# A change to a kernel

A Trainium2 kernel in raw Bass. Each change is traced through the code before it is run; then its result is given, and at the end why.

## The inputs

From the reference program:

~~~python
kernel_name = 'mk_macaron_d1_jaxref_r4_7f045b'
~~~

The reference program's inputs, by name, type and shape:

~~~text
L0_attn_hidden: float32 [8, 1024, 256]
L0_attn_Wk: float32 [64, 256]
L0_attn_Wv: float32 [64, 256]
L0_attn_Wq: float32 [64, 256]
L0_attn_Wo: float32 [256, 64]
L0_attn_ckw: float32 [64, 4]
L0_attn_ckb: float32 [64]
L0_attn_cvw: float32 [64, 4]
L0_attn_cvb: float32 [64]
L0_attn_cqw: float32 [64, 4]
L0_attn_cqb: float32 [64]
L0_attn_mW1: float32 [64, 64]
L0_attn_mW2: float32 [64, 64]
L0_attn_aW: float32 [64, 256]
L0_attn_ab: float32 [64]
L0_attn_eW: float32 [64, 256]
L0_attn_eb: float32 [64]
L0_attn_tW: float32 [64, 256]
L0_attn_tb: float32 [64]
L0_attn_norm_g: float32 [256]
L0_attn_gW: float32 [256, 256]
L0_attn_gb: float32 [256]
L0_ffn_gate_w: float32 [256, 8]
L0_ffn_w1: float32 [8, 256, 1024]
L0_ffn_w2: float32 [8, 1024, 256]
~~~

## The kernel

This version passes the check below. Parts that the changes do not touch are left out, as marked.

~~~python
from contextlib import ExitStack
import concourse.bass as bass
from concourse import mybir
F32 = mybir.dt.float32
F32R = mybir.dt.float32r
BF16 = mybir.dt.bfloat16
I32 = mybir.dt.int32
ALU = mybir.AluOpType
ACT = mybir.ActivationFunctionType
AX = mybir.AxisListType
P = 128
B, S, H = 8, 1024, 256
D = 64
CH = 128
# ... lines 15 to 17 left out
KH = H // P
E, F, CAP = 8, 1024, 320
SLOTS = E * CAP
ST = SLOTS // P
PAIRS = E // 2
PT = ST // PAIRS
TURNS = (PT + 1) // 2
KF = F // P
# ... lines 26 to 28 left out
TAPS = 4
# ... lines 30 to 39 left out
class Router:
    def __init__(self, nc, sems, ctx, ps, t, name, tiles, blocks):
        def sb(n, shape, dt=F32):
            return ctx.enter_context(nc.sbuf_tensor(f"{name}_{n}", shape, dt))
# ... lines 44 to 117 left out
    def hots(self, dve, q):
        v, t, n = self.nc.vector, self.t, self.tiles
        hot, rows, pairs, shape = self.col_hot, self.row_hot, n // 2, [P, n // 2, ST, 2]
# ... lines 121 to 192 left out
        def sb(n, unit, dt):
            shape = [P, KH, F] if unit[0] == "up" else [P, KF, H]
            return ctx.enter_context(nc.sbuf_tensor(f"{name}_{n}_{unit[0]}{unit[1]}", shape, dt))
        self.nc, self.t, self.rows_dram, self.passes_before = nc, t, rows_dram, passes_before
        self.rows = t["rows"]
# ... lines 198 to 231 left out
def experts(nc, sems, ctx, ps, t, name, weights, result_dram, x_copy=None, copied=None, later=None, spent=None):
    def sem(n):
        return sems[n]
    def sb(n, shape, dt=F32):
        return ctx.enter_context(nc.sbuf_tensor(f"{name}_{n}", shape, dt))
    UP, DOWN = Weights.UNITS[0:2], Weights.UNITS[2:4]
    rows, gathered, before = weights.rows, weights.gathered, weights.passes_before * PAIRS
# ... lines 239 to 282 left out
    with nc.Block() as block:
        @block.sync
        def _(sp):
# ... lines 286 to 301 left out
            if later:
                for u in UP:
                    sp.wait_ge(weights.low_done[u], PAIRS * KF)
                for dst, src in later.loads:
                    sp.dma_start(dst, src).then_inc(later.loaded, 16)
# ... lines 307 to 309 left out
        def _(pool):
            def power_of(nth, n):
                pool.wait_ge(var_done, nth + 1)
                nc.gpsimd.tensor_tensor(rstd[:, n], var_eps[:, n], t["minus_half"][:, n], ALU.pow).then_inc(rstd_done, 1)
# ... lines 314 to 344 left out
        def _(dve):
# ... lines 346 to 369 left out
            def split_turned(g, i):
                dve.wait_ge(turned_copied, TURNS * g + i + 1)
                n = slice(TILES[i].start * P, TILES[i].stop * P)
                v.tensor_tensor(normedT_low[:, :, n], normedT[:, :, n], normedT_high[:, :, n].bitcast(F32),
                                ALU.subtract).then_inc(turned_split, 1)
# ... lines 375 to 464 left out
        def _(act):
# ... lines 466 to 475 left out
            def turned_tiles(g, i, first):
# ... lines 477 to 480 left out
                src = ps[:, i % 2, 0:KH * (n.stop - n.start)].rearrange("p (k c) -> p k c", k=KH)
                s.copy(normedT[:, :, n], src)
                s.copy(normedT_high[:, :, n], src).then_inc(turned_copied, 1)
# ... lines 484 to 486 left out
            def relu(g, i, f, first):
# ... lines 488 to 490 left out
                src = ps[:, 2 + (KF * i + f) % 3, :]
                s.activation(shared[i][:, f, :], src[:, SHARED[i]], ACT.Relu).then_inc(shared_done, 1)
                s.activation(hidden_high[i][:, f, :], src[:, WHOLE[i]], ACT.Relu).then_inc(relu_done, 1)
# ... lines 494 to 522 left out
        def _(pe):
            mm = nc.tensor.matmul
# ... lines 525 to 609 left out
def first_route(nc, sems, moe, ctx, ps, t, xT_dram, weights, x_copy, x_copied):
    def sem(n):
        return sems[n]
    def sb(n, shape, dt=F32):
        return ctx.enter_context(nc.sbuf_tensor(f"first_{n}", shape, dt))
# ... lines 615 to 628 left out
    with nc.Block() as block:
# ... lines 630 to 642 left out
        def _(act):
            for dst, src in loads:
                act.dma_start(dst, src).then_inc(consts, 16)
            for i in range(GROUPS):
# ... lines 647 to 649 left out
                nc.scalar.copy(along[i % 2][:].rearrange("p h c -> p (h c)"), ps[:, i % 2, 0:2 * P]).then_inc(copied, 1)
# ... lines 651 to 656 left out
        def _(dve):
            v = nc.vector
            v.memset(t["gate_c"][:], 0.0).then_inc(prepared, 1)
            v.memset(t["minus_half"][:], -0.5).then_inc(prepared, 1)
# ... lines 661 to 679 left out
        def _(pe):
            mm = nc.tensor.matmul
# ... lines 682 to 695 left out
                    last = nc.tensor.transpose(ps[:, 4 + i // 2, at * P:(at + 1) * P], along[i % 2][:, h, :], t["ident"][:])
# ... lines 697 to 713 left out
class AttentionInputs:
    def __init__(self, nc, ctx, sems, t, d):
        def sb(n, shape):
            return ctx.enter_context(nc.sbuf_tensor(f"att_{n}", shape, F32))
        stage, start, gate, x2T = (t["raw"][u][:].rearrange("p k n -> p (k n)") for u in Weights.UNITS)
        cols = KH * (3 * P + H + D)
        self.conv_kv, self.conv_q = sb("conv_kv", [P, TAPS + 1]), sb("conv_q", [P, TAPS + 1])
        self.b_ae, self.b_gt, self.w_o, self.mean = sb("b_ae", [P, 1]), sb("b_gt", [P, H + D]), sb("w_o", [P, H]), sb("mean", [P, P])
        self.one_fold, self.fold_low = sb("fold", [P, D]), sb("fold_low", [P, D])
        self.read_w = sb("read_w", [P, B, P])
        self.w_high, self.w_low = (ctx.enter_context(nc.sbuf_tensor(f"att_w_{n}", [P, KH, 3 * P + H + D], F32R))
                                   for n in ("high", "low"))
        self.w = stage[:, 0:cols].rearrange("p (k n) -> p k n", k=KH)
# ... lines 727 to 733 stand in the diff
        self.folded, self.rounded = sems["folded"], sems["rounded"]
        self.x_loaded, self.x_loaded_late = sems["x_loaded"], sems["x_loaded_late"]
        self.loaded = sems["consts"]
        self.loads = [
            (self.w, d["w_x"].rearrange("(k p) n -> p k n", p=P)), (self.w_o[0:D, :], d["w_o"]), (self.w_o[D:P, :], d["w_o"]),
# ... lines 739 to 746 stand in the diff
        dve.wait_ge(self.loaded, 16 * len(self.loads))
        w_gate = self.w[:, :, 3 * P:3 * P + H]
        v.tensor_tensor(w_gate, w_gate, bc(self.norm_g.unsqueeze(1), [P, KH, H]), ALU.mult).then_inc(self.folded, 1)
        v.tensor_tensor(self.b_gt[:, 0:H], self.b_gt[:, 0:H], self.norm_g, ALU.mult).then_inc(self.folded, 1)
    def round_high(self, act):
        act.wait_ge(self.folded, 2)
        self.nc.scalar.copy(self.w_high[:], self.w).then_inc(self.rounded, 1)
# ... lines 754 to 757 left out
    def load_first(self, sp):
        x = self.x1.rearrange("(b c t) h -> c t b h", b=B, t=CH)[0:1, :, :, :].rearrange("o t b h -> t (o b) h")
        for n, done in ((slice(0, B // 2), self.x_loaded), (slice(B // 2, B), self.x_loaded_late)):
            sp.dma_start(self.x_norm[:, n, :], x[:, n, :]).then_inc(done, 16)
def memory_attention(nc, sems, moe, ctx, ps, t, x_dram, out_dram, given):
    def sem(n):
        return sems[n]
    def sb(n, shape, dt=F32):
        return ctx.enter_context(nc.sbuf_tensor(f"att_{n}", shape, dt))
    def two(n, shape):
        return [sb(f"{n}{i}", shape) for i in range(2)]
    HALF = B // 2
    HW = HALF * CH
    w_high, w_low, w_o, mean, x_norm, x_res = (
        given.w_high, given.w_low, given.w_o, given.mean, given.x_norm, given.x_res)
    KV_COLS, QQ_COLS, AE_COLS, GT_COLS = slice(0, P), slice(P, 2 * P), slice(2 * P, 3 * P), slice(3 * P, 3 * P + H + D)
    conv_kv, conv_q, b_ae, b_gt = given.conv_kv, given.conv_q, given.b_ae, given.b_gt
    fold, fold_low = given.one_fold, given.fold_low
# ... lines 776 to 778 left out
    raw_kv, raw_q = sb("raw_kv", [P, B, TAPS - 1 + CH]), sb("raw_q", [P, B, TAPS - 1 + CH])
    keep, eta = sb("keep", [P, B, CH]), sb("eta", [P, B, CH])
    mom = sb("mom", [P, B, CH])
    sig_ae = mom[:].rearrange("p b n -> p (b n)")
    carry = sb("carry", [P, B, CH])
# ... lines 784 to 797 stand in the diff
    dpre, grad_w1, grad_w2 = sb("dpre", [P, B, D]), sb("grad_w1", [P, B, D]), sb("grad_w2", [P, B, D])
# ... lines 799 to 801 left out
    hid2, hid2_ab = (sb(n, [P, B, CH]) for n in ("hid2", "hid2_ab"))
    P2 = hid2
    retrieved = sb("retrieved", [P, HALF, CH])
    o_sq = squares[:].rearrange("p a b n -> p (a b n)")[:, 0:HALF * H].rearrange("p (b n) -> p b n", n=H)
    o_sum, o_mean, o_rs = sb("o_sum", [P, B]), sb("o_mean", [P, B]), sb("o_rs", [P, B])
    x2T = given.x2T
    along = sb("along", [P, 2, P])
    unread = sb("unread", [P, 1])
# ... lines 810 to 816 left out
    kv_conv, q_conv, halo_kv, halo_q = sem("kv_conv"), sem("q_conv"), sem("halo_kv"), sem("halo_q")
# ... lines 818 to 820 left out
    gate_made, gate_read = sem("gate_made"), sem("gate_read")
    t_abs, t_exp, t_ln, t_soft, t_sum, theta_ready = (sem(n) for n in ("t_abs", "t_exp", "t_ln", "t_soft", "t_sum", "theta_ready"))
    k_turned, k_squared, km_ready, knorm_ready = (sem(n) for n in ("k_turned", "k_squared", "km_ready", "knorm_ready"))
    qk_made, p1_ready = sem("qk_made"), sem("p1_ready")
    pre_made, bend_ready, hid_ready, tmp_ready, slope_ready = (sem(n) for n in ("pre_made", "bend_ready", "hid_ready", "tmp_ready", "slope_ready"))
# ... lines 826 to 830 left out
    state_made, state_copied, state_turned, w2_copied, gram_made, gram_copied = (
        sem(n) for n in ("state_made", "state_copied", "state_turned", "w2_copied", "gram_made", "gram_copied"))
    o_made, o_squared, o_meaned, o_rs_ready, gated_ready = (sem(n) for n in ("o_made", "o_squared", "o_meaned", "o_rs_ready", "gated_ready"))
    res_loaded, x2_ready, x2_stored, x2_turned, x2_turned_copied = (
        sem(n) for n in ("res_loaded", "x2_ready", "x2_stored", "x2_turned", "x2_turned_copied"))
    lg_made, lg_along, lg_turned, lg_read = sem("lg_made"), sem("lg_along"), sem("lg_turned"), sem("lg_read")
    x2_late = sem("x2_late")
    b_halved = sem("b_halved")
    half_b_ae = sb("half_b_ae", [P, 1])
    x_normed_late = sem("x_normed_late")
    x_v = x_dram.rearrange("(b c t) h -> c t b h", b=B, t=CH)
    out_v = out_dram.rearrange("(b c t) h -> c t b h", b=B, t=CH)
    def step_of(a, c):
        return a[bass.ds(c, 1), :, :, :].rearrange("o t b h -> t (o b) h")
    loads = given.loads
    A, BB, C, DD = (ps[:, 2 * i:2 * i + 2, :] for i in range(4))
# ... lines 847 to 852 stand in the diff
    with nc.Block() as block:
# ... lines 854 to 874 left out
        def _(pool):
            g = nc.gpsimd
            def prep(c, very_first):
                pool.wait_ge(ab_ready, c + 1)
                pool.wait_ge(q_conv, TAPS * c + TAPS)
                if not very_first:
                    pool.wait_ge(pre2_made, c)
                g.tensor_tensor(QAB[:], Q[:], AB[:], ALU.mult).then_inc(qab_ready, 1)
                g.tensor_tensor(MIX[:, :, 0:D], bc(fold[:].unsqueeze(1), [P, B, D]),
                                bc(AB[:, :, CH - 1:CH], [P, B, D]), ALU.mult).then_inc(mix_ready, 1)
                g.tensor_tensor(MIX[:, :, D:P], bc(fold_low[:].unsqueeze(1), [P, B, D]),
                                bc(carry[:, :, CH - 1:CH], [P, B, D]), ALU.mult).then_inc(mix_ready, 1)
            def hidden(c, par, first):
                pool.wait_ge(ends_ready, c + 1)
                pool.wait_ge(hid_ready, c + 1)
                if not first:
                    pool.wait_ge(state_made, c)
                g.tensor_tensor(hid_m[:], bc(hid[:].unsqueeze(2), [P, B, 2, D]),
                                bc(ENDS[par][:].unsqueeze(3), [P, B, 2, D]), ALU.mult).then_inc(hid_m_ready, 1)
            def setup():
                g.memset(carry[0:D, :, :], 0.0).then_inc(folded, 1)
                g.memset(state[0][D:P, :, :], 0.0).then_inc(folded, 1)
                pool.wait_ge(folded, 7)
            def first_norm(h):
                n = slice(h * HALF, (h + 1) * HALF)
                pool.wait_ge(var_done, h + 1)
                g.tensor_tensor(rstd[:, n], var_eps[:, n], t["minus_half"][:, n], ALU.pow).then_inc(rstd_done, 1)
# ... lines 902 to 905 left out
            def norm(c):
                pool.wait_ge(var_done, c + 2)
                g.tensor_tensor(rstd[:], var_eps[:], t["minus_half"][:, 0:B], ALU.pow).then_inc(rstd_done, 1)
                pool.wait_ge(rstd_done, c + 2)
                g.tensor_tensor(shift[:], minus_mean[:], rstd[:], ALU.mult).then_inc(shift_ready, 1)
            def gradient_norm(c):
                pool.wait_ge(n_clipped, c + 1)
                g.tensor_tensor(n5[:], n4[:], t["minus_half"][:, 0:B], ALU.pow).then_inc(powered, 1)
            def output_power(c, h):
                n = slice(h * HALF, (h + 1) * HALF)
                pool.wait_ge(o_meaned, 2 * c + h + 1)
                g.tensor_tensor(o_rs[:, n], o_mean[:, n], t["minus_half"][:, n], ALU.pow).then_inc(o_rs_ready, 1)
# ... lines 918 to 951 left out
        def _(dve):
            v = nc.vector
            def start():
# ... lines 955 to 957 left out
                v.memset(spare[:], 0.0).then_inc(lg_read, 1)
                v.tensor_scalar(half_b_ae[:], b_ae[:], 0.5, None, ALU.mult).then_inc(b_halved, 1)
                v.memset(raw_kv[:, :, 0:TAPS - 1], 0.0).then_inc(halo_kv, 1)
                v.memset(raw_q[:, :, 0:TAPS - 1], 0.0).then_inc(halo_q, 1)
# ... lines 962 to 972 left out
            def stats_of(c):
                dve.wait_ge(x_loaded, 16 * c + 16)
                dve.wait_ge(x_normed, B * c - HALF)
                moments_of(c, range(B))
            def first_stats():
                dve.wait_ge(x_loaded, 16)
                moments_of(0, range(0, HALF))
                dve.wait_ge(x_loaded_late, 16)
                moments_of(0, range(HALF, B))
                dve.wait_ge(rstd_done, 2)
# ... lines 983 to 990 stand in the diff
                                    ALU.subtract).then_inc(x_turned_split, 1)
            def tap(c, lane, n):
                y, x, w, done = lane
                j = TAPS - 1 - n
                dve.wait_ge(done, TAPS * c + n)
                v.scalar_tensor_tensor(y[:], x[:, :, j:j + CH], w[:, j:j + 1], y[:], ALU.mult,
                                       ALU.add).then_inc(done, 1)
            def convolve_keys(c, par):
                for n in range(1, TAPS):
                    tap(c, (KV[par], raw_kv, conv_kv, kv_conv), n)
                dve.wait_ge(kv_conv, TAPS * c + TAPS)
                v.tensor_copy(raw_kv[:, :, 0:TAPS - 1], raw_kv[:, :, CH:CH + TAPS - 1]).then_inc(halo_kv, 1)
            def convolve_queries(c):
                for n in range(1, TAPS - 1):
                    tap(c, (Q, raw_q, conv_q, q_conv), n)
                convolve_rest(c)
            def convolve(c, par):
                lanes = [(KV[par], raw_kv, conv_kv, kv_conv), (Q, raw_q, conv_q, q_conv)]
                for n in range(1, TAPS - 1):
                    for lane in lanes:
                        tap(c, lane, n)
                tap(c, lanes[0], TAPS - 1)
                dve.wait_ge(kv_conv, TAPS * c + TAPS)
                v.tensor_copy(raw_kv[:, :, 0:TAPS - 1], raw_kv[:, :, CH:CH + TAPS - 1]).then_inc(halo_kv, 1)
            def convolve_rest(c):
                tap(c, (Q, raw_q, conv_q, q_conv), TAPS - 1)
                dve.wait_ge(q_conv, TAPS * c + TAPS)
                v.tensor_copy(raw_q[:, :, 0:TAPS - 1], raw_q[:, :, CH:CH + TAPS - 1]).then_inc(halo_q, 1)
# ... lines 1019 to 1030 left out
            def memory_scans(c, very_first):
                dve.wait_ge(keep_ready, c + 1)
                dve.wait_ge(mom_ready, c + 1)
                if not very_first:
                    dve.wait_ge(p2_ready, c)
                    dve.wait_ge(p1_ready, c)
                    dve.wait_ge(hid2_ab_ready, c)
                    dve.wait_ge(mix_ready, 2 * c)
                v.tensor_tensor_scan(run(M[:]), run(keep[:]), run(mom[:]), 0.0, ALU.mult, ALU.add).then_inc(m_ready, 1)
# ... lines 1040 to 1043 left out
            def ends(c, par, first):
# ... lines 1045 to 1048 left out
                v.tensor_copy(ENDS[par][:, :, 1:2], mom[:, :, CH - 1:CH]).then_inc(ends_ready, 1)
            def gates(c, par, pairs, first, first_chunk=False):
                if not first:
                    dve.wait_ge(x2_ready, 2 * c - 2)
                for i in pairs:
                    dve.wait_ge(gate_made, 4 * c + i + 1)
                    src = FIRST_GATES[i] if first_chunk else A if i % 2 else BB
                    v.tensor_tensor(GATES[par][:, 2 * i:2 * i + 2, :], src[:, :, 0:H + D],
                                    bc(b_gt[:].unsqueeze(1), [P, 2, H + D]), ALU.add).then_inc(gate_read, 1)
            def thetas(c, par):
                dve.wait_ge(t_ln, c + 1)
                v.scalar_tensor_tensor(theta_log[:], GATES[par][:, :, H:], 0.0, theta_log[:], ALU.max,
                                       ALU.add).then_inc(t_soft, 1)
                dve.wait_ge(t_soft, c + 1)
                v.tensor_reduce(theta_sum[:], theta_log[:], AX.X, ALU.add).then_inc(t_sum, 1)
                dve.wait_ge(t_sum, c + 1)
                v.tensor_scalar(THETA[par][:], theta_sum[:], -0.1 * 0.2 / D, None, ALU.mult).then_inc(theta_ready, 1)
            def keys(c, par, first):
# ... lines 1067 to 1070 left out
                v.tensor_tensor(KM[:], bc(wide(BB)[:, :, 0:D].unsqueeze(2), [P, B, 2, D]),
                                bc(ENDS[par][:].unsqueeze(3), [P, B, 2, D]), ALU.mult).then_inc(km_ready, 1)
# ... lines 1073 to 1084 stand in the diff
            def residual(c):
                dve.wait_ge(res_made, c + 1)
                dve.wait_ge(slope_ready, c + 1)
                v.scalar_tensor_tensor(dpre[:], wide(C)[:, :, D:P], 0.5, slope[:], ALU.mult, ALU.mult).then_inc(dpre_ready, 1)
            def gradient_norms(c, par):
# ... lines 1090 to 1092 left out
                dve.wait_ge(knorm_ready, c + 1)
# ... lines 1094 to 1108 left out
            def decayed_hidden(c):
                dve.wait_ge(hid2_ready, c + 1)
                v.tensor_tensor(hid2_ab[:], hid2[:], AB[:], ALU.mult).then_inc(hid2_ab_ready, 1)
            def second_scores(c, par):
                dve.wait_ge(hh_made, c + 1)
                dve.wait_ge(hid2_ab_ready, c + 1)
                v.tensor_tensor(P2[:], wide(DD), M[:], ALU.mult).then_inc(p2_ready, 1)
            def output_mean(c, h):
                n = slice(h * HALF, (h + 1) * HALF)
                dve.wait_ge(o_squared, B * c + HALF * (h + 1))
                v.tensor_scalar(o_mean[:, n], o_sum[:, n], 1.0 / H, EPS, ALU.mult, ALU.add).then_inc(o_meaned, 1)
            def gated_output(c, par, h, src=DD):
                dve.wait_ge(o_rs_ready, 2 * c + h + 1)
                src = src.rearrange("p a (b n) -> p (a b) n", n=H)
                for b in range(HALF):
                    bb = h * HALF + b
                    last = v.scalar_tensor_tensor(GATES[par][:, bb, 0:H], src[:, b, :], o_rs[:, bb:bb + 1],
                                                  GATES[par][:, bb, 0:H], ALU.mult, ALU.mult)
                last.then_inc(gated_ready, 1)
            def logits(c):
                dve.wait_ge(lg_turned, c + 1)
                v.tensor_copy(t["logits"][:].rearrange("p (b c) e -> p b c e", c=NCH)[:, :, bass.ds(c, 1), :],
                              C[:, 1, 2 * P:4 * P].rearrange("p (b o w) -> p b o w", o=1, w=GATE_COLS)[:, :, :, 0:E]
                              ).then_inc(lg_read, 1)
            def step(c, par, first, last, norm_too=True):
# ... lines 1134 to 1162 left out
                output_mean(c, 0)
                if norm_too:
# ... lines 1165 to 1172 stand in the diff
                    dve.wait_ge(gated_ready, 2 * c + 2)
                    v.tensor_tensor(x_res[:, HALF:B, :], x_res[:, HALF:B, :], GATES[par][:, HALF:B, 0:H],
# ... lines 1175 to 1181 stand in the diff
            gates(0, 0, (0, 1), True, True)
            momentum_scans(0)
# ... lines 1184 to 1186 left out
            carry_scans(0, True)
            residual(0)
# ... lines 1189 to 1195 stand in the diff
                step(i * 2 + 1, 1, False, False)
                step(i * 2 + 2, 0, False, False)
# ... lines 1198 to 1202 left out
        def _(act):
            s = nc.scalar
# ... lines 1205 to 1211 stand in the diff
                    s.copy(xT_high[:, :, h * HW:(h + 1) * HW], src).then_inc(x_turned_copied, 1)
            def logits(c):
                act.wait_ge(lg_made, c + 1)
                s.copy(along[:].rearrange("p h c -> p (h c)"), C[:, 1, 0:2 * CH]).then_inc(lg_along, 1)
            def normalise_batches(batches):
                for b in batches:
                    s.activation(x_norm[:, b, :], x_norm[:, b, :], ACT.Identity, bias=shift[:, b:b + 1],
                                 scale=rstd[:, b:b + 1]).then_inc(x_normed, 1)
# ... lines 1220 to 1222 left out
            def first_normalise():
                act.wait_ge(shift_ready, 1)
                normalise_batches(range(0, HALF))
            def kv_projection(c):
                act.wait_ge(halo_kv, c + 1)
                act.wait_ge(kv_made, c + 1)
                s.copy(raw_kv[:, :, TAPS - 1:], wide(A)).then_inc(kv_copied, 1)
            def last_tap(c, par, first):
# ... lines 1231 to 1233 left out
                s.activation(KV[par][:], raw_kv[:, :, TAPS - 1:], ACT.Identity, bias=conv_kv[:, TAPS:TAPS + 1],
                             scale=conv_kv[:, TAPS - 1:TAPS]).then_inc(kv_conv, 1)
            def q_projection(c, very_first):
                act.wait_ge(halo_q, c + 1)
                act.wait_ge(q_made, c + 1)
# ... lines 1239 to 1245 stand in the diff
            def sigmoids(c, first):
                act.wait_ge(b_halved, 1)
# ... lines 1248 to 1250 left out
                s.activation(sig_ae, (BB if first else A).rearrange("p a n -> p (a n)"), ACT.Tanh,
                             bias=half_b_ae[:, 0:1], scale=0.5).then_inc(ae_sig, 1)
            def rates(c, first):
                src = DD if first else BB
# ... lines 1255 to 1257 left out
                s.activation(carry[0:D, :, 0:1], wide(src)[0:D, :, 0:1], ACT.Copy, bias=0.95, scale=-0.05)
                s.activation(keep[:, :, 1:], wide(src)[:, :, 1:], ACT.Copy, bias=0.95, scale=-0.05).then_inc(keep_ready, 1)
                act.wait_ge(rates_made, 2 * c + 2)
                s.activation(lead[D:P, :, 0:1], wide(A)[D:P, :, 0:1], ACT.Copy, bias=0.5, scale=0.45)
                s.activation(eta[:, :, 1:], wide(A)[:, :, 1:], ACT.Copy, bias=0.5, scale=0.45).then_inc(eta_ready, 1)
            def thetas(c, par, first):
                act.wait_ge(gate_read, 4 * c + 4)
                if not first:
                    act.wait_ge(t_sum, c)
                s.activation(theta_log[:], GATES[par][:, :, H:], ACT.Abs).then_inc(t_abs, 1)
                act.wait_ge(t_abs, c + 1)
# ... lines 1269 to 1274 stand in the diff
                else:
                    act.wait_ge(km_ready, c + 1)
# ... lines 1277 to 1289 stand in the diff
                if not first:
                    output_norms(c - 1, first, 1)
                    act.wait_ge(o_squared, B * c)
                s.activation(squares[:, 0, :, :], hid[:], ACT.Square).then_inc(squared, 1)
            def gradients(c):
                act.wait_ge(dpre_ready, c + 1)
                s.activation(squares[:, 1, :, :], wide(C)[:, :, 0:D], ACT.Square).then_inc(squared, 1)
                s.activation(squares[:, 2, :, :], dpre[:], ACT.Square).then_inc(squared, 1)
            def second_hidden(c):
                act.wait_ge(pre2_made, c + 1)
                s.activation(hid2[:], wide(DD), ACT.Silu).then_inc(hid2_ready, 1)
            def retrieve(c):
                act.wait_ge(ret_made, c + 1)
                s.copy(retrieved[:], paired).then_inc(ret_copied, 1)
# ... lines 1304 to 1311 stand in the diff
                s.mul(read_w[D:P, :, D:P], wide(C)[D:P, :, 0:D], -1.0).then_inc(w2_copied, 1)
            def new_gram(n):
                act.wait_ge(gram_made, n + 1)
                s.copy(read_w[0:D, :, D:P],
                       C[0:D, 0, :].rearrange("p (b n) -> p b n", n=D)).then_inc(gram_copied, 1)
            def output_norms(c, first, h, src=DD):
                act.wait_ge(o_made, 2 * c + h + 1)
                if h or not first:
                    act.wait_ge(o_squared, B * c + HALF * h)
                if h == 0 and not first:
                    act.wait_ge(o_meaned, 2 * c)
                o = src.rearrange("p a (b n) -> p (a b) n", n=H)
                for b in range(HALF):
                    bb = h * HALF + b
                    s.activation(o_sq[:, b, :], o[:, b, :], ACT.Square,
                                 accum_out=o_sum[:, bb:bb + 1]).then_inc(o_squared, 1)
            def result_turned(c, h, src=DD):
                act.wait_ge(x2_turned, 2 * c + h + 1)
                s.copy(x2T[:, :, h * HW:(h + 1) * HW], src).then_inc(x2_turned_copied, 1)
            def step(c, par, first, last, load=True, final=False):
                if not last:
                    turned(c + 1, False, load)
# ... lines 1334 to 1339 stand in the diff
                    result_turned(c - 1, 0)
# ... lines 1341 to 1358 left out
                    normalise(c + 2)
# ... lines 1360 to 1368 stand in the diff
            s.copy(idents[:], bc(t["ident"][:].unsqueeze(1), [P, B, CH])).then_inc(folded, 1)
# ... lines 1370 to 1374 left out
            last_tap(0, 0, True)
# ... lines 1376 to 1382 stand in the diff
            gradients(0)
# ... lines 1384 to 1391 left out
            result_turned(NCH - 1, 0, BB)
            result_turned(NCH - 1, 1, DD)
            logits(NCH - 1)
        @block.tensor
# ... lines 1396 to 1407 stand in the diff
                                                       x_norm[:, h * HALF + b, k * P:(k + 1) * P], t["ident"][:])
                    last.then_inc(x_turned, 1)
            def passes(dst, high_l, low_l, high_r, low_r, start, stop):
                mm(dst, high_l, high_r, start=start, stop=False)
                mm(dst, high_l, low_r, start=False, stop=False)
                return mm(dst, low_l, high_r, start=False, stop=stop)
# ... lines 1414 to 1423 left out
            def kv_projection(c):
                pe.wait_ge(x_turned_split, 2 * c + 2)
                project(c, A, KV_COLS, kv_made)
            def q_projection(c, dst=BB):
# ... lines 1428 to 1438 left out
            def gate_pair(c, i, dst):
                for j in range(2):
                    b = 2 * i + j
                    n = slice(b * CH, (b + 1) * CH)
# ... lines 1443 to 1446 left out
            def gates(c, pairs):
                for i in pairs:
# ... lines 1449 to 1452 left out
                    else:
                        pe.wait_ge(gate_read, 4 * c + i - 1)
                    gate_pair(c, i, A if i % 2 else BB)
            def turn_keys(par, dst):
                for b in range(B):
                    last = nc.tensor.transpose(wide(dst)[:, b, :], KV[par][:, b, :], t["ident"][:])
                last.then_inc(k_turned, 1)
# ... lines 1460 to 1466 stand in the diff
                turn_keys(par, BB)
            def queries(c, par):
# ... lines 1469 to 1487 stand in the diff
            def residual(c, par):
                pe.wait_ge(hid_turned_copied, c + 1)
                pe.wait_ge(gram_copied, c + 1)
                for b in range(B):
                    last = mm(wide(C)[:, b, :], KV[par][:, b, :], read_w[:, b, :], start=True, stop=True)
                last.then_inc(res_made, 1)
            def second_hidden(c, par, first):
                pe.wait_ge(grad_w1_ready, c + 1)
                pe.wait_ge(p1_ready, c + 1)
                pe.wait_ge(qab_ready, c + 1)
                if not first:
# ... lines 1499 to 1505 stand in the diff
            def second_scores(c, par):
                pe.wait_ge(hid2_ready, c + 1)
                for b in range(B):
                    last = mm(wide(DD)[:, b, :], KV[par][0:D, b, :], hid2[0:D, b, :], start=True, stop=True)
                last.then_inc(hh_made, 1)
            def retrieve(c, par):
                pe.wait_ge(hid2_ab_ready, c + 1)
# ... lines 1513 to 1519 stand in the diff
            def new_state(c, par):
                pe.wait_ge(mix_ready, 2 * c + 2)
                pe.wait_ge(km_ready, c + 1)
                pe.wait_ge(hid_m_ready, c + 1)
# ... lines 1524 to 1530 stand in the diff
                              start=False, stop=True, skip_group_check=True)
# ... lines 1532 to 1538 stand in the diff
                pe.wait_ge(w2_copied, n + 1)
                for b in range(B):
                    w2 = read_w[D:P, b, D:P]
                    last = mm(C[0:D, 0, b * D:(b + 1) * D], w2, w2, start=True, stop=True)
                last.then_inc(gram_made, 1)
            def outputs(c, h, dst=DD):
                if h == 0:
                    pe.wait_ge(ret_copied, c + 1)
                elif dst is DD:
                    pe.wait_ge(gated_ready, 2 * c + 1)
                for s in range(2 * h, 2 * h + 2):
                    for rows, b in pair_of(s):
                        last = mm(dst[:, b % HALF // 2, (b % 2) * H:(b % 2 + 1) * H], retrieved[rows, s, :], w_o[rows, :],
# ... lines 1552 to 1587 left out
                    last = nc.tensor.transpose(C[:, 1, (2 + h) * P:(3 + h) * P], along[:, h, :], t["ident"][:])
# ... lines 1589 to 1592 left out
            def step(c, par, first, last):
# ... lines 1594 to 1607 left out
                if last:
# ... lines 1609 to 1615 left out
                    outputs(c, 1, A)
# ... lines 1617 to 1621 left out
                pe.wait_ge(state_copied, 2 * c + 2)
                turn_state(state[1 - par])
# ... lines 1624 to 1630 left out
                gates(c + 1, (0, 1))
                retrieve(c, par)
# ... lines 1633 to 1640 stand in the diff
            pe.wait_ge(folded, 7)
            turn_state(state[0])
            unread_products(5, 1, DD)
# ... lines 1644 to 1646 left out
            project_half(0, A, KV_COLS)
            pe.wait_ge(x_turned_split, 2)
            project_half(1, A, KV_COLS).then_inc(kv_made, 1)
            ae_projection(0, BB)
            pe.wait_ge(gram_copied, 1)
            q_projection(0, C)
            rates(0, True)
            gate_pair(0, 0, FIRST_GATES[0])
# ... lines 1655 to 1661 stand in the diff
            gate_pair(0, 3, FIRST_GATES[3])
            keys(0, 0, True)
            queries(0, 0)
            hidden_turned(0)
            residual(0, 0)
            step(0, 0, True, False)
            with pe.Fori(0, NCH // 2 - 1) as i:
                step(i * 2 + 1, 1, False, False)
                step(i * 2 + 2, 0, False, False)
            step(NCH - 1, 1, False, True)
            last_turn_result(NCH - 1)
            pe.wait_ge(lg_read, NCH)
            logit_products(NCH - 1)
            logit_turn(NCH - 1)
def build(nc, d):
    with ExitStack() as sems, ExitStack() as first_sems, ExitStack() as whole:
        def keep(n, shape, dt=F32):
            return whole.enter_context(nc.sbuf_tensor(n, shape, dt))
        ps = whole.enter_context(nc.psum_tensor("ps", [P, 8, 512], F32))
        t = {
            "ident": keep("ident", [P, P]), "partition": keep("partition", [P, 1]),
# ... lines 1683 to 1686 left out
            "minus_half": keep("minus_half", [P, B]), "logits": keep("logits", [P, NT, E]),
            "gather_index": keep("gather_index", [P, ST], I32), "scatter_index": keep("scatter_index", [P, ST], I32),
            "w1": d["w1"], "w2": d["w2"], "rows": keep("weights_rows", [P, ST, H]),
# ... lines 1690 to 1694 left out
        x1 = nc.dram_tensor("x1", (TOK, H), F32, kind="Internal").ap()
        first = Semaphores(nc, first_sems, "first_")
# ... lines 1697 to 1699 left out
        given = AttentionInputs(nc, whole, att, t, {**d, "x1": x1})
# ... lines 1701 to 1754 left out
~~~

## The check

Each version is built for the chip and then run in the instruction-level simulator with its race detector on. The run must end, and the outputs must be finite and agree with the reference within bounds. A version can fail by a data race, a semaphore race, a deadlock, NaN or inf, wrong values, a read of memory that it has not written, or a refusal by the build. The simulator fills memory that was never written with NaN and refuses most reads of bytes that still belong to an earlier tile.

## Change 1, to the kernel above

~~~diff
--- before.py
+++ after.py
@@ -727,7 +727,7 @@
         self.lent = [a[:, i * B * CH:(i + 1) * B * CH].rearrange("p (b n) -> p b n", b=B) for a in (stage, gate)
                      for i in range(2)]
         self.x2T = x2T.rearrange("p (k n) -> p k n", k=KH)
-        self.state = start[:, 0:3 * D * B].rearrange("p (b n) -> p b n", b=B)
+        self.state = start[:, 0:2 * D * B].rearrange("p (b n) -> p b n", b=B)
         self.norm_g = start[:, 3 * D * B:3 * D * B + H]
         self.x_norm, self.x_res = (t["rows"][:, i * B:(i + 1) * B, :] for i in range(2))
         self.nc, self.x1 = nc, d["x1"]
@@ -739,8 +739,7 @@
             (self.conv_kv[:], d["conv_kv"]), (self.conv_q[:], d["conv_q"]),
             (self.b_ae[:], d["b_ae"]), (self.b_gt[:, H:], d["b_t"]), (self.b_gt[:, 0:H], d["b_g"]), (self.norm_g, d["norm_g"]),
             (self.mean[:], d["mean"]), (self.one_fold[:], d["fold"]),
-            (self.fold_low[:], d["fold_low"]), (self.state[0:D, :, 0:D], d["w1T"]),
-            (self.state[0:D, :, D:2 * D], d["w1T"]), (self.state[0:D, :, 2 * D:3 * D], d["w2T"]),
+            (self.fold_low[:], d["fold_low"]), (self.state[0:D, :, 0:D], d["w1T"]), (self.state[0:D, :, D:2 * D], d["w2T"]),
             (self.read_w[0:D, :, 0:D], d["w2T"]), (self.read_w[D:P, :, 0:D], d["minus_i"])]
     def fold(self, dve):
         v = self.nc.vector
@@ -784,14 +783,15 @@
     theta_log = sb("theta_log", [P, B, D])
     theta_sum = sb("theta_sum", [P, B])
     lead, idents = sb("lead", [P, B, CH]), sb("idents", [P, B, CH])
-    Q, QAB = given.lent[0:2]
+    QW, QAB = sb("QW", [P, B, CH + D]), given.lent[1]
+    Q = QW[:, :, 0:CH]
     KV = given.lent[2:4]
-    P1, M, AB = sb("P1", [P, B, CH]), sb("M", [P, B, CH]), sb("AB", [P, B, CH])
+    P1, M, AB = sb("P1", [P, B, CH]), sb("M", [P, B, CH]), given.lent[0]
     spare = sb("spare", [P, 1])
     KM, MIX = sb("KM", [P, B, 2, D]), sb("MIX", [P, B, P])
     GATES, ENDS = two("GATES", [P, B, H + D]), two("ENDS", [P, B, 2])
     THETA, KNORM = two("THETA", [P, B]), two("KNORM", [P, B])
-    state, read_w = [given.state, sb("state1", [P, B, 3 * D])], given.read_w
+    state, read_w = [given.state, sb("state1", [P, B, 2 * D])], given.read_w
     bend, hid, slope = sb("bend", [P, B, D]), sb("hid", [P, B, D]), sb("slope", [P, B, D])
     hid_m = sb("hid_m", [P, B, 2, D])
     squares = sb("squares", [P, 3, B, D])
@@ -847,6 +847,10 @@
     def wide(pair):
         return pair.rearrange("p a (b n) -> p (a b) n", n=CH)
     FIRST_GATES = BB, A, DD, BB
+    def key_products(half):
+        return half[:, :, 0:2 * (CH + D)].rearrange("p a (b n) -> p a b n", n=CH + D)
+    def in_fours(a, h):
+        return a[:, h * HALF:(h + 1) * HALF, :].rearrange("p (a b) n -> p a b n", b=2)
     paired = DD[:, 0, :].rearrange("p (s n) -> p s n", n=CH)
     def pair_of(s):
         return [(slice(q * D, (q + 1) * D), s // 2 * HALF + 2 * q + s % 2) for q in range(2)]
@@ -983,8 +987,8 @@
                 for b in range(HALF, B):
                     v.tensor_scalar(x_norm[:, b, :], x_norm[:, b, :], moments[:, b, 0:1], rstd[:, b:b + 1], ALU.subtract,
                                     ALU.mult).then_inc(x_normed_late, 1)
-            def split_turned(c):
-                for h, src in enumerate((A, BB)):
+            def split_turned(c, first=False):
+                for h, src in enumerate((A, BB) if first else (BB, A)):
                     dve.wait_ge(x_turned_copied, 2 * c + h + 1)
                     n = slice(h * HW, (h + 1) * HW)
                     v.tensor_tensor(xT_low[:, :, n], src, xT_high[:, :, n].bitcast(F32),
@@ -1073,12 +1077,17 @@
             def key_norms(c, par, sq=k_sq):
                 dve.wait_ge(k_squared, c + 1)
                 v.tensor_reduce(KNORM[par][:], sq[:], AX.X, ALU.add).then_inc(knorm_ready, 1)
+            def first_scores():
+                dve.wait_ge(qk_made, 2)
+                v.tensor_tensor(P1[:], wide(A), M[:], ALU.mult).then_inc(p1_ready, 1)
             def scores(c):
-                dve.wait_ge(qk_made, c + 1)
-                v.tensor_tensor(P1[:], wide(A), M[:], ALU.mult).then_inc(p1_ready, 1)
+                for h, src in enumerate((A, C)):
+                    dve.wait_ge(bend_ready, 2 * c + h + 1)
+                    last = v.tensor_tensor(in_fours(P1, h), key_products(src)[:, :, :, 0:CH], in_fours(M, h), ALU.mult)
+                last.then_inc(p1_ready, 1)
             def slope_of(c):
                 dve.wait_ge(hid_ready, c + 1)
-                dve.wait_ge(bend_ready, c + 1)
+                dve.wait_ge(bend_ready, 2 * c + 2)
                 v.scalar_tensor_tensor(slope[:], hid[:], 1.0, bend[:], ALU.subtract, ALU.mult).then_inc(tmp_ready, 1)
                 dve.wait_ge(tmp_ready, c + 1)
                 v.scalar_tensor_tensor(slope[:], hid[:], 1.0, slope[:], ALU.add, ALU.subtract).then_inc(slope_ready, 1)
@@ -1165,8 +1174,9 @@
                     keys(c + 1, 1 - par, False)
                 if not last:
                     scores(c + 1)
+                gated_output(c, par, 0)
+                if not last:
                     key_norms(c + 1, 1 - par)
-                gated_output(c, par, 0)
                 if last:
                     output_mean(c, 1)
                     gated_output(c, par, 1, A)
@@ -1175,7 +1185,7 @@
                                     ALU.add).then_inc(x2_late, 1)
             start()
             first_stats()
-            split_turned(0)
+            split_turned(0, True)
             convolve_keys(0, 0)
             stats_of(1)
             convolve_queries(0)
@@ -1189,7 +1199,7 @@
             decay_scans(0)
             ends(0, 0, True)
             keys(0, 0, True)
-            scores(0)
+            first_scores()
             key_norms(0, 0, first_k_sq)
             step(0, 0, True, False)
             with dve.Fori(0, NCH // 2 - 2) as i:
@@ -1205,7 +1215,7 @@
             def turned(c, first, load=True):
                 if not first:
                     act.wait_ge(gate_made, 4 * c)
-                for h, src in enumerate((A, BB)):
+                for h, src in enumerate((A, BB) if first else (BB, A)):
                     act.wait_ge(x_turned, 2 * c + h + 1)
                     if h and load:
                         act.dma_start(x_norm[:], step_of(x_v, c + 1)).then_inc(x_loaded, 16)
@@ -1239,7 +1249,7 @@
                 s.copy(raw_q[:, :, TAPS - 1:], wide(C if very_first else BB)).then_inc(q_copied, 1)
                 if not very_first:
                     act.wait_ge(qab_ready, c)
-                    act.wait_ge(qk_made, c)
+                    act.wait_ge(qk_made, 2 * c)
                 act.wait_ge(q_copied, c + 1)
                 s.activation(Q[:], raw_q[:, :, TAPS - 1:], ACT.Identity, bias=conv_q[:, TAPS:TAPS + 1],
                              scale=conv_q[:, TAPS - 1:TAPS]).then_inc(q_conv, 1)
@@ -1269,6 +1279,7 @@
                 s.activation(theta_log[:], theta_log[:], ACT.Exp, scale=-1.0).then_inc(t_exp, 1)
                 act.wait_ge(t_exp, c + 1)
                 s.activation(theta_log[:], theta_log[:], ACT.Ln, bias=1.0).then_inc(t_ln, 1)
+                s.activation(unread[:], t["minus_half"][:, 0:1], ACT.Silu)
             def keys(c, first, final=False):
                 if final:
                     act.wait_ge(k_turned, c + 1)
@@ -1277,13 +1288,20 @@
                 if not first:
                     act.wait_ge(grad_w1_ready, c)
                 s.activation((first_k_sq if first else k_sq)[:], wide(BB)[:, :, 0:D], ACT.Square).then_inc(k_squared, 1)
-            def hidden(c, first):
-                act.wait_ge(pre_made, c + 1)
-                if not first:
+            def first_hidden():
+                act.wait_ge(pre_made, 1)
+                s.activation(hid[:], wide(C)[:, :, 0:D], ACT.Silu).then_inc(hid_ready, 1)
+                s.activation(bend[:], wide(C)[:, :, 0:D], ACT.Tanh, scale=0.5).then_inc(bend_ready, 2)
+            def hidden(c, h):
+                act.wait_ge(qk_made, 2 * c + h + 1)
+                if h == 0:
                     act.wait_ge(slope_ready, c)
                     act.wait_ge(hid_m_ready, c)
-                s.activation(hid[:], wide(C)[:, :, 0:D], ACT.Silu).then_inc(hid_ready, 1)
-                s.activation(bend[:], wide(C)[:, :, 0:D], ACT.Tanh, scale=0.5).then_inc(bend_ready, 1)
+                src = key_products(C if h else A)[:, :, :, CH:]
+                last = s.activation(in_fours(hid, h), src, ACT.Silu)
+                if h:
+                    last.then_inc(hid_ready, 1)
+                s.activation(in_fours(bend, h), src, ACT.Tanh, scale=0.5).then_inc(bend_ready, 1)
             def hidden_turned(c, par, first):
                 act.wait_ge(hid_turned, c + 1)
                 s.copy(KV[par][0:D, :, :], wide(C)[0:D, :, :]).then_inc(hid_turned_copied, 1)
@@ -1304,8 +1322,8 @@
             def new_state(c, par):
                 act.wait_ge(state_made, c + 1)
                 new = wide(C)
-                s.copy(state[1 - par][:, :, 0:D], new[:, :, 0:D])
-                s.copy(state[1 - par][:, :, D:3 * D], new).then_inc(state_copied, 1)
+                s.copy(QW[0:D, :, CH:], new[0:D, :, 0:D])
+                s.copy(state[1 - par][:], new).then_inc(state_copied, 1)
                 s.copy(read_w[0:D, :, 0:D], new[0:D, :, D:P]).then_inc(state_copied, 1)
             def new_turned(n):
                 act.wait_ge(state_turned, n + 1)
@@ -1334,6 +1352,7 @@
                 if not first:
                     hidden_turned(c, par, first)
                     gradients(c)
+                    thetas(c, par, False)
                 if not last:
                     kv_projection(c + 1)
                 if not first:
@@ -1360,9 +1379,9 @@
                 retrieve(c)
                 output_norms(c, first, 0)
                 if not last:
-                    thetas(c + 1, 1 - par, False)
+                    hidden(c + 1, 0)
                     keys(c + 1, False, final)
-                    hidden(c + 1, False)
+                    hidden(c + 1, 1)
                 if last:
                     output_norms(c, first, 1, A)
             s.activation(unread[:], t["minus_half"][:, 0:1], ACT.Silu)
@@ -1376,7 +1395,7 @@
             sigmoids(0, True)
             q_projection(0, True)
             rates(0, True)
-            hidden(0, True)
+            first_hidden()
             normalise(1)
             hidden_turned(0, 0, True)
             thetas(0, 0, True)
@@ -1396,12 +1415,12 @@
         def _(pe):
             mm = nc.tensor.matmul
             def turn_x(c, first):
-                for h, dst in enumerate((A, BB)):
+                for h, dst in enumerate((A, BB) if first else (BB, A)):
                     if first:
                         pe.wait_ge(x_normed_late if h else x_normed, HALF)
                     else:
                         pe.wait_ge(x_normed, B * c + HALF * h)
-                        pe.wait_ge(p1_ready if h == 0 else knorm_ready, c)
+                        pe.wait_ge(p1_ready if h else k_squared, c)
                     for b in range(HALF):
                         for k in range(KH):
                             last = nc.tensor.transpose(dst[:, k, b * CH:(b + 1) * CH],
@@ -1460,7 +1479,7 @@
             def score(par, dst):
                 for b in range(B):
                     last = mm(wide(dst)[:, b, :], KV[par][0:D, b, :], Q[0:D, b, :], start=True, stop=True)
-                last.then_inc(qk_made, 1)
+                last.then_inc(qk_made, 2)
             def keys(c, par, first=False):
                 pe.wait_ge(kv_conv, TAPS * c + TAPS)
                 pe.wait_ge(gate_read, 4 * c + (4 if first else 3))
@@ -1469,19 +1488,28 @@
                 pe.wait_ge(q_conv, TAPS * c + TAPS)
                 pe.wait_ge(gate_read, 4 * c + 4)
                 score(par, A)
-            def hidden(c, par, first):
-                pe.wait_ge(kv_conv, TAPS * c + TAPS)
-                pe.wait_ge(gram_copied, c + 1)
-                if not first:
-                    pe.wait_ge(state_copied, 2 * c)
-                    pe.wait_ge(lg_read, c)
+            def queries_hidden(c, par):
+                pe.wait_ge(q_conv, TAPS * c + TAPS)
+                pe.wait_ge(state_copied, 2 * c)
+                pe.wait_ge(gate_read, 4 * c + 4)
+                for h, dst in enumerate((A, C)):
+                    if h:
+                        pe.wait_ge(gram_copied, c + 1)
+                        pe.wait_ge(lg_read, c)
+                    for j in range(HALF):
+                        b = h * HALF + j
+                        last = mm(key_products(dst)[:, j // 2, j % 2, :], KV[par][0:D, b, :], QW[0:D, b, :],
+                                  start=True, stop=True)
+                    last.then_inc(qk_made, 1)
+            def hidden(par):
+                pe.wait_ge(gram_copied, 1)
                 for b in range(B):
                     last = mm(wide(C)[:, b, 0:D], KV[par][0:D, b, :], state[par][0:D, b, 0:D], start=True, stop=True)
                 last.then_inc(pre_made, 1)
             def hidden_turned(c):
                 pe.wait_ge(consts, 16 * len(loads))
                 pe.wait_ge(hid_ready, c + 1)
-                pe.wait_ge(bend_ready, c + 1)
+                pe.wait_ge(bend_ready, 2 * c + 2)
                 for b in range(B):
                     last = nc.tensor.transpose(wide(C)[0:D, b, :], hid[:, b, :], t["ident"][:])
                 last.then_inc(hid_turned, 1)
@@ -1499,7 +1527,7 @@
                     pe.wait_ge(x2_turned_copied, 2 * c)
                 for b in range(B):
                     for rows in (slice(0, D), slice(D, P)):
-                        mm(wide(DD)[rows, b, :], state[par][:, b, rows], QAB[:, b, :], start=True, stop=False)
+                        mm(wide(DD)[rows, b, :], state[par][:, b, 0:D], QAB[:, b, :], start=True, stop=False)
                     for rows in (slice(0, D), slice(D, P)):
                         last = mm(wide(DD)[rows, b, :], grad_w1[:, b, :], P1[:, b, :], start=False, stop=True)
                 last.then_inc(pre2_made, 1)
@@ -1513,7 +1541,7 @@
                 pe.wait_ge(p2_ready, c + 1)
                 for s in range(HALF):
                     for rows, b in pair_of(s):
-                        mm(paired[rows, s, :], state[par][:, b, 2 * D:3 * D], hid2_ab[:, b, :], start=True, stop=False)
+                        mm(paired[rows, s, :], state[par][:, b, D:2 * D], hid2_ab[:, b, :], start=True, stop=False)
                     for rows, b in pair_of(s):
                         last = mm(paired[rows, s, :], grad_w2[:, b, :], P2[:, b, :], start=False, stop=True)
                 last.then_inc(ret_made, 1)
@@ -1524,7 +1552,7 @@
                 pe.wait_ge(grad_w2_ready, c + 1)
                 for b in range(B):
                     dst = wide(C)[:, b, :]
-                    mm(dst, MIX[:, b, :], state[par][:, b, D:3 * D], start=True, stop=False, skip_group_check=True)
+                    mm(dst, MIX[:, b, :], state[par][:, b, :], start=True, stop=False, skip_group_check=True)
                     mm(dst[:, 0:D], KM[:, b, :, :].rearrange("p a n -> p (a n)"), grad_w1[:, b, :],
                        start=False, stop=False, skip_group_check=True)
                     last = mm(dst[:, D:P], hid_m[:, b, :, :].rearrange("p a n -> p (a n)"), grad_w2[:, b, :],
@@ -1532,7 +1560,7 @@
                 last.then_inc(state_made, 1)
             def turn_state(st):
                 for b in range(B):
-                    last = nc.tensor.transpose(wide(C)[:, b, :], st[:, b, D:3 * D], t["ident"][:])
+                    last = nc.tensor.transpose(wide(C)[:, b, :], st[:, b, :], t["ident"][:])
                 last.then_inc(state_turned, 1)
             def gram(n):
                 pe.wait_ge(consts, 16 * len(loads))
@@ -1633,8 +1661,7 @@
                 gates(c + 1, (2, 3))
                 outputs(c, 0)
                 keys(c + 1, 1 - par)
-                queries(c + 1, 1 - par)
-                hidden(c + 1, 1 - par, False)
+                queries_hidden(c + 1, 1 - par)
             pe.wait_ge(rounded, 2)
             unread_products(8, 0)
             pe.wait_ge(consts, 16 * len(loads))
@@ -1655,7 +1682,7 @@
             pe.wait_ge(eta_ready, 1)
             gate_pair(0, 1, FIRST_GATES[1])
             pe.wait_ge(q_copied, 1)
-            hidden(0, 0, True)
+            hidden(0)
             pe.wait_ge(keep_ready, 1)
             gate_pair(0, 2, FIRST_GATES[2])
             pe.wait_ge(gate_read, 1)
~~~

### Trace

1. The hunks in order.
- `given.state` and `state1` shrink from 3D to 2D columns per batch. The DMA list loses one entry.
- `Q` becomes columns 0:128 of a new `QW` [P, 8, 192]. `AB` moves from its own tensor to `lent[0]`.
- New helpers `key_products` (4 batches, 192 columns each, over two banks) and `in_fours`.
- `split_turned`, `turned` and `turn_x` use (BB, A) for later chunks. The h=0 wait becomes `k_squared`.
- `scores` reads A and then C after `bend_ready` 2c+1 and 2c+2; `first_scores` waits `qk_made` 2.
- DVE `gated_output` moves ahead of `key_norms`.
- ACT: `qk_made` counts by 2c, there is an unread Silu, and `hidden` is split in halves. `new_state` writes `QW`, and `thetas(c)` moves into `step(c)`.
- PE: `score` increments by 2. `queries_hidden` replaces `queries` plus `hidden` for later chunks. The state slices are renumbered.

2. Space. `QW` takes 8·192·4 = 6144 bytes per partition. `AB` gives back 8·128·4 = 4096, and `state1` gives back 6144 − 4096 = 2048. The net growth is zero.

3. State layout. The load puts w1T at 0:D and w2T at D:2D. The old D:3D held (w1T, w2T), and the new `st[:, b, :]` holds the same pair. `second_hidden` needs w1 for both row halves and now takes `0:D` twice. `retrieve` takes `D:2 * D`, which is w2. The copy `state[1 - par][:]` from `wide(C)` is [P, 8, 128] on both sides. `norm_g` still starts at 3·D·B, clear of the smaller state. Waits use `len(loads)`, so the shorter list stays consistent.

4. `AB` over the staged weights. `self.w` fills stage columns 0:1408, so `lent[0]` (0:1024) held raw weights. Could a decay scan overwrite them before rounding? PE starts with `pe.wait_ge(rounded, 2)`, and its rates products lead to `keep_ready`, for which the memory scans wait. The decay scan's own body is left out. A later reload of stage would sit in left-out code, so nothing is concluded there.

5. `QW` weight columns. Who writes 0:D, columns 128:192, before the first read? Chunk 0 uses `hidden(par)` from `state[0]`. `queries_hidden(1)` waits `state_copied` 2. `new_state(0)` gives two increments, and its unsignalled `QW` copy precedes both on ACT, whose queue is strict FIFO. Overwriting: `new_state(1)` waits `state_made` 2, issued on PE after `queries_hidden(1)`. The Trainium skill states that matmuls complete in program order, so this closes. D:P of these columns is never read, as PE reads `QW[0:D, b, :]`.

6. Counts. `score` gives `qk_made` 2 for chunk 0, and each later chunk gives 1+1. `hidden(1, 0)` waits 3, `hidden(1, 1)` waits 4, and `q_projection(1)` waits 2. Chunk 7 waits 15 and 16. `bend_ready`: `first_hidden` gives 2; chunk 1 gives 3 and 4; `slope_of(7)` waits 16. Is an increment of 2 on a compute instruction legal? The Trainium skill's constraint list speaks of compute semaphores counting by 1. The call takes a count, and no printed check refuses 2. This stays a small risk.

7. Products. Each bank takes two outputs of 192 fp32 at 0 and 192, ending at 384 of 512. Every one is `start=True, stop=True`, so clearing bits loses no partial sum. The DVE and ACT views have three free dimensions, as has the existing `KM` operand. At most one input is in PSUM.

8. Bank sharing in A and C. ACT reads A for Silu and Tanh, and DVE reads A only after `bend_ready` 2c+1. PE meanwhile writes C. For C, DVE waits 2c+2. A is free at the start because `gate_read` 4c+4 covers gate 3. C has `gram_copied` and `lg_read`. ACT and DVE therefore never read the same half together.

9. `turn_x` into BB. Its wait changed from `knorm_ready` to `k_squared`. DVE `keys` also reads BB for `KM`. ACT `keys` waits `km_ready` c+1 before the square, except when `final`, and after the final keys no chunk is turned. The A half waits `p1_ready` c, and that `P1` follows ACT's reads of A. `turned` and `split_turned` swap the same way, and `kv_projection` waits for both splits.

10. C after `queries_hidden`. DVE now reads scores of batches 4 to 7 from C once `bend_ready` reaches 2c+2. PE `hidden_turned(c)` overwrites C after `hid_ready` c+1 and the same `bend_ready` 2c+2. Its own lines carry no `p1_ready` wait. Can they overlap in chunk 3? `turn_x(4)` waits `p1_ready` 4 and orders them if it stands before `hidden_turned(3)`. ACT's `step` has `turned(c + 1, ...)` before `hidden_turned(c, ...)`, which fits that order.

11. The same in chunk 7, where no next x is turned. The other order comes from `outputs(6, 1)`, which waits `gated_ready` 13. That increment is from `gated_output(6, par, 0)`, placed by this change directly after `scores(7)` on DVE. If that call precedes `hidden_turned(7)`, C is safe; if it follows, PE writes C beside the DVE read. PE lines 1594 to 1607 hold the order and are left out. This is the one place where a race is possible.

12. `thetas` move. ACT `thetas(c)` now follows `gradients(c)`, which needs `dpre_ready` from DVE `residual(c)`. DVE `thetas(c)` must not stand before that residual. Its call is in left-out lines. Chunk 0 on ACT runs `thetas` before `gradients`, so it decides nothing. `theta_log` reuse is held by `t_sum` c.

13. DVE and ACT progress. DVE: `keys(c+1)`, then `scores` waits `bend_ready`. ACT: `hidden(c+1, 0)`, `keys` (needs `km_ready`, already issued by DVE), then `hidden(c+1, 1)`. PE has issued both halves by then. `gated_output` needs Pool's power, which follows `output_mean`, earlier on DVE. No printed cycle appears. The later `key_norms` is guarded against the next `k_sq` write by `grad_w1_ready`.

14. Weighing. The riskiest access is the DVE read of C against `hidden_turned`. `pe.wait_ge(p1_ready if h else k_squared, c)` closes it for middle chunks, and `gated_ready` probably does for the last. A race in chunk 7 ranks first among the failures, then a stall over `thetas`. The printed counts, shapes and space all agree, so a pass is somewhat more likely than not.

Verdict before the run: it passes the check (chance of passing: 62 in 100).

### Result

The version failed with a data race.

~~~text
RaceCondition: Single-core race (core 0)
READ(weights_raw_down0) without proper synchronization with prior op WRITE(weights_raw_down0) which is DVE instruction #421, but this READ is only synchronized with DVE instructions through #418.
Prior Instruction I-2988 : DVE TensorScalarPtr wait:S[att_kv_conv]>=3 out=[dt.float32@weights_raw_down0_set:[[2048, 128], [1, 1024]]] in=[dt.float32@att_raw_kv_set:[[1048, 128], [131, 8], [1, 128]], dt.float32@att_conv_kv_set:[[5, 128], [1, 1]], dt.float32@weights_raw_down0_set:[[2048, 128], [1, 1024]]] op0=AluOpType.mult reverse0=False op1=AluOpType.add reverse1=False apply_transpose=False is_tensor_scalar_addr=False is_scalar_tensor_tensor=True is_tensor_tensor_scan=False negate_second_output=False  update:S[att_kv_conv]++1
Current Instruction I-4604 :  PE Matmult wait:S[att_gram_copied]>=1 out=[dt.float32@ps_set+2048:[[4096, 128], [1, 64]]] in=[dt.float32@weights_raw_up1_set:[[2048, 64], [1, 64]], dt.float32@weights_raw_down0_set:[[2048, 64], [1, 128]]] start_tensor_calc=True stop_tensor_calc=True tile_size=(64, 128) tile_position=(0, 0) 
~~~

## Trying a fix

The PE `Matmult` I-4604 waits `att_gram_copied` 1 and reads `weights_raw_down0` as a [64, 128] operand: `KV[par][0:D, b, :]` in `hidden(par)`. The unfinished writer, DVE #421 with `kv_conv` >= 3, is `tap` n=3 of `convolve_keys(0, 0)`. `last_tap` gives count 1 and taps 1 to 3 give 2 to 4, so complete keys mean count 4. The read is ordered only through DVE #418. Rewriting `hidden` dropped `pe.wait_ge(kv_conv, TAPS * c + TAPS)`. The call stands before `keys(0, 0, True)`, so that wait comes too late; `queries_hidden` follows `keys` and is covered. The wait belongs in `hidden`. A similar omission is in `hidden_turned`: C now also holds scores, whose DVE read ends at `p1_ready` c+1, for which its own lines never wait.

~~~diff
--- before.py
+++ after.py
@@ -1503,4 +1503,5 @@
                     last.then_inc(qk_made, 1)
             def hidden(par):
+                pe.wait_ge(kv_conv, TAPS)
                 pe.wait_ge(gram_copied, 1)
                 for b in range(B):
@@ -1511,4 +1512,5 @@
                 pe.wait_ge(hid_ready, c + 1)
                 pe.wait_ge(bend_ready, 2 * c + 2)
+                pe.wait_ge(p1_ready, c + 1)
                 for b in range(B):
                     last = nc.tensor.transpose(wide(C)[0:D, b, :], hid[:, b, :], t["ident"][:])
~~~

Count 4 of `kv_conv` comes from the last key tap, which needs nothing from `hidden`, and the old kernel waited there too. `p1_ready` c+1 follows `first_scores` or `scores`, whose printed waits need only products issued before `hidden_turned`; no cycle appears. No space or count changes. The remaining risk is a second fault hidden behind the first, chiefly the moved `thetas` against the left-out DVE order. A pass is more likely than not. Chance of passing: 70 in 100.

The patched version deadlocked.

~~~text
DeadlockException: Deadlock detected!
simulate(): machine quiescent with 33 timeline(s) still parked — deadlock:
  core 0 I-2755: parked on SemWait { wait: SyncWait { sync_type: semaphore, id: 192, ant_name: Some("att_ab_ready"), wait_mode: sem_ge_imm, wait_value: Some(1), wait_reg: None }, receive_overhead_ns: 8 }
  core 0 I-3043: parked on SemWait { wait: SyncWait { sync_type: semaphore, id: 218, ant_name: Some("att_res_made"), wait_mode: sem_ge_imm, wait_value: Some(1), wait_reg: None }, receive_overhead_ns: 11 }
  core 0 I-3903: parked on SemWait { wait: SyncWait { sync_type: semaphore, id: 215, ant_name: Some("att_hid_turned"), wait_mode: sem_ge_imm, wait_value: Some(1), wait_reg: None }, receive_overhead_ns: 8 }
  core 0 I-3904: parked on DeviceAcquire { device: Engine { engine: Activation, component: WAIT_STAGE }, role: OTHER, parts: DeviceParts { mask: 65535, mode: 0 } }
[cut]
~~~

### A second try, on top of the first

The first cause stands and its race no longer shows; the patch's second line was wrong. `hidden_turned(0)` on PE waits `p1_ready` 1, but DVE calls `residual(0)` before `decay_scans(0)` and `first_scores()`, which makes that count. `residual(0)` is I-3043, parked on `att_res_made` 1; PE `residual(0, 0)` comes after `hidden_turned(0)`, so the cycle closes. I-3903 on `att_hid_turned` 1 is ACT `hidden_turned`; I-2755 on `att_ab_ready` 1 is Pool `prep`, which needs the scans behind DVE's `residual(0)`. The message is cut before any PE line. Chunk 0 scores stand in A, so C needs no such wait there. From chunk 1, `scores` stands in the preceding DVE `step`, likely before that chunk's residual. The wait therefore has to skip chunk 0 only.

~~~diff
--- before.py
+++ after.py
@@ -1508,9 +1508,10 @@
                     last = mm(wide(C)[:, b, 0:D], KV[par][0:D, b, :], state[par][0:D, b, 0:D], start=True, stop=True)
                 last.then_inc(pre_made, 1)
-            def hidden_turned(c):
+            def hidden_turned(c, first=False):
                 pe.wait_ge(consts, 16 * len(loads))
                 pe.wait_ge(hid_ready, c + 1)
                 pe.wait_ge(bend_ready, 2 * c + 2)
-                pe.wait_ge(p1_ready, c + 1)
+                if not first:
+                    pe.wait_ge(p1_ready, c + 1)
                 for b in range(B):
                     last = nc.tensor.transpose(wide(C)[0:D, b, :], hid[:, b, :], t["ident"][:])
@@ -1692,5 +1693,5 @@
             keys(0, 0, True)
             queries(0, 0)
-            hidden_turned(0)
+            hidden_turned(0, True)
             residual(0, 0)
             step(0, 0, True, False)
~~~

Chunk 0 is back to its former waits, so `res_made` 1 can arrive. For later chunks `p1_ready` c+1 needs only `bend_ready`, for which `hidden_turned` waits anyway, and DVE work of the preceding step, which needs no product from `hidden_turned(c)`. The `kv_conv` wait stays. What remains is a fault in later chunks that neither run has reached, chiefly the order of the moved `thetas` in left-out lines. A pass is somewhat more likely than not. Chance of passing: 72 in 100.

The patched version passed the check.

The run confirms that `pe.wait_ge(kv_conv, TAPS)` cures the race and that skipping chunk 0 clears the deadlock; it was not run on a chip. The later `p1_ready` wait was not tested alone, so its need is unproven, and it holds `hidden_turned` behind the scores. The first forecast's "no cycle appears" was false: `residual(0)` precedes `first_scores()`. That Pool's `ab_ready` "needs the scans" rests on left-out lines. So does the second try's claim that the DVE work before the later scores "needs no product from `hidden_turned(c)`"; the run shows only that no stall followed.

## Why change 1 failed

The deciding rule is the Trainium skill's, in its architecture overview: engines run in parallel and are ordered only through semaphores. Before the change, `pe.wait_ge(kv_conv, TAPS * c + TAPS)` protected the key operand; `gram_copied` says nothing about `KV`. A chip could therefore read a partly convolved key; harm there follows from that page, not from a run. A wait must also not need work queued behind its own consumer.

The trace in hindsight. Step 5 went wrong by omission. It wrote "Chunk 0 uses `hidden(par)` from `state[0]`", checked the state operand and left the other operand, `KV[par][0:D, b, :]`, without a writer. Step 1 had not listed the removed wait either.

Step 11's "the one place where a race is possible" was therefore false, and step 14 ranked the wrong place first. The suspicion of steps 10 and 11, the DVE read of C against `hidden_turned`, was not settled by these runs. The patched version waits for `p1_ready` c+1 there from chunk 1 on, which orders that read before the write. The stall that step 14 feared over `thetas` did not appear in the patched version. The sums of step 2 stand.

To carry over. When a function is split into a first-trip form and a loop form, list every wait that the old body held, and for each operand of either form find the remaining wait that orders it after its last writer. Before adding a wait to a shared body, check the order on the other engines for every trip, the first included.
